# A change to a kernel

A Trainium2 kernel in raw Bass. Each change is traced through the code before it is run; then its result is given, and at the end why.

## The inputs

The reference program's inputs, by name, type and shape:

~~~text
x: float32 [8, 512, 256]
ctx_1024: float32 [8, 1601, 256]
L0_xattn_Wq: float32 [256, 256]
L0_xattn_bq: float32 [256]
L0_xattn_Wk: float32 [256, 256]
L0_xattn_bk: float32 [256]
L0_xattn_Wv: float32 [256, 256]
L0_xattn_bv: float32 [256]
L0_xattn_Wo: float32 [256, 256]
L0_xattn_bo: float32 [256]
L0_ffn_w_gate: float32 [704, 256]
L0_ffn_w_up: float32 [704, 256]
L0_ffn_w_down: float32 [256, 704]
~~~

## The kernel

This version passes the check below. Parts that the changes do not touch are left out, as marked.

~~~python
import concourse.bass as bass
from concourse import mybir
from contextlib import ExitStack
F32 = mybir.dt.float32
BF16 = mybir.dt.bfloat16
I32 = mybir.dt.int32
ALU = mybir.AluOpType
ACT = mybir.ActivationFunctionType
AX = mybir.AxisListType
B, S, E, T, H, D = 8, 512, 256, 1601, 16, 16
I = 704
NC2 = E // 128
QT = S // 128
NKT = 13
KROWS = [124, 124] + [123] * 11
KOFF = [sum(KROWS[:i]) for i in range(NKT)]
CW = [401, 400, 400, 400]
COFF = [0, 401, 801, 1201]
TP = 1602
HG = 4
NG = H // HG
STEPS = NG * NKT
NB = 16
NF = (I + 127) // 128
FW = [128] * (I // 128) + ([I % 128] if I % 128 else [])
IH = I // 2
WP = 88
WT = I // WP
K_PARTS = [0, 0, 0, 1, 1, 2]
Q_PARTS = [0, 1, 2, 0, 1, 0]
NBLK = len(K_PARTS)
MAXROW = NBLK * D
SCALE = float(D) ** -0.5
TINY = 1e-12
ROUND = 1.5 * 2.0 ** 22
EXPONENT = 0x7F800000
LN_EPS = 1e-5
G_LAST = (NG - 1) * NKT
PVT_LAST = ("pvT", NG - 1, 0)
EARLY = {38: [("ctxT", 0, 0), ("ctxT", 1, 0)], 39: [("xnT", 0, 0), ("xnT", 1, 0)], 40: [("q", 0, 0), ("ctxT", 2, 0)],
         41: [("q", 1, 0), ("ctxT", 3, 0), ("k", 0, 0)], 42: [("ctxT", 4, 0), ("ctxT", 5, 0), ("k", 1, 0)],
         43: [("ctxT", 6, 0), ("k", 2, 0)], 44: [("k", 3, 0)]}
MAX_EARLY = {50: 4, 51: 5}
PE_ORDER = [("pv", 0), ("r", 2), ("v", 0), ("r", 3), PVT_LAST, ("r", 3), ("v", 1), ("attT", 0), ("attT", 1), ("r", 3),
            ("o", 0), ("r", 3), ("o", 1), ("r", 3)] + [("v", j) for j in range(2, 7)] + [("k", c) for c in range(4)] \
    + [("xqT", 0), ("xqT", 1), ("r", 3)] + [("gu", t) for t in range(QT)]
R_PRE = sum(x[1] for x in PE_ORDER if x[0] == "r")
DVE_ORDER = [("r", 5), PVT_LAST, ("r", 6), ("o", 0), ("r", 3), ("o", 1), ("norm", 0)]
DVE_BETWEEN = []
G_SPLITS = NC2 + len(CW)
def ring_jobs(mine):
    jobs = []
    for name, key in (x[:2] for x in PE_ORDER):
        for n, width in ((("gate", 2),) if name == "gu" else ((name, 1),)):
            if n not in ("r", "pv", "pvT") and mine(n, key):
                jobs.append((n, key, width, "F" if n in ("attT", "o", "xqT", "gate") else "P"))
    return jobs
def vector_takes(name, key):
    return name == "o"
A_JOBS = ring_jobs(lambda name, key: not vector_takes(name, key))
D_JOBS = ring_jobs(vector_takes)
class Ring:
    def __init__(self, jobs):
        self.index = {(n, k): i for i, (n, k, _, _) in enumerate(jobs)}
        self.kind = [f for _, _, _, f in jobs]
        self.banks, at = [], 0
        for _, _, w, _ in jobs:
            self.banks.append((0, 1) if w == 2 else (at,))
            at = 0 if w == 2 else 1 - at
        self.n, self.n_p = len(jobs), self.kind.count("P")
    def runs(self, it, i):
        return it.kind == "loop" or self.kind[i] == ("P" if it.kind == "first" else "F")
    def value(self, it, count):
        ran = sum(self.runs(it, i) for i in range(count))
        return ran if it.kind == "first" else it.b(self.n, self.n_p - self.n + ran)
    def done(self, it, name, key):
        return self.value(it, self.index[(name, key)] + 1)
    def free(self, it, name, key):
        i = self.index[(name, key)]
        prior = [j for j in range(i) if set(self.banks[j]) & set(self.banks[i]) and self.runs(it, j)]
        return self.value(it, prior[-1] + 1) if prior else 0
    def all_done(self, it):
        return self.value(it, self.n)
A = Ring(A_JOBS)
DR = Ring(D_JOBS)
class Iteration:
    def __init__(self, kind, i, ahead):
        self.kind, self.i, self.ahead = kind, i, ahead
    def b(self, per, k):
        if isinstance(self.i, int):
            return (self.i + self.ahead) * per + k
        assert self.ahead * per + k > 0
        return self.i * per + (self.ahead * per + k)
    def f(self, per, k):
        return self.b(per, k - per)
R_MAX = HG * QT * len(CW)
R_PER_STEP = 5
NM_LAG = 3
R_MORE = {}
R_EARLY = 16
HQT_AT = (6, 11, 20, 27)
FFN_FRONT = {0: [("max", 0)], 1: [("scales", 0)], 2: [("max", 1)], 3: [("scales", 1)], 4: [("power", 0)], 5: [("magic", 0)],
             16: [("power", 2)], 17: [("magic", 2)], 23: [("power", 3)], 24: [("magic", 3)]}
FFN_BACK = {8: [("power", 1), ("magic", 1)], 12: [("max", 2), ("scales", 2)], 21: [("max", 3), ("scales", 3)]}
HQT = [[("hqT", t, half) for half in range(2)] for t in range(QT)]
def r_plan():
    stream = [("max", g, j) for g in range(NG) for j in range(R_MAX)]
    for g in range(NG):
        stream.insert(min((g + 1) * R_MAX + NM_LAG + g, len(stream)), ("nm", g, 0))
    n0 = R_MAX + 1 + R_EARLY
    before, stream = stream[:n0], stream[n0:]
    steps = []
    for n in range(G_LAST):
        g, kt = divmod(n, NKT)
        k = R_PER_STEP + R_MORE.get(n, 0)
        jobs, stream = stream[:k], stream[k:]
        for _, later, _ in jobs:
            assert n < later * NKT - 1
        if g > 0 and kt == 1:
            jobs.append(("pvT", g - 1, 0))
        steps.append(jobs)
    assert not stream
    return before, steps
R_BEFORE, R_STEPS = r_plan()
for step, count in MAX_EARLY.items():
    EARLY[step], R_BEFORE = EARLY.get(step, []) + R_BEFORE[:count], R_BEFORE[count:]
def ffn_jobs(n):
    jobs = []
    for t, at in enumerate(HQT_AT):
        if n == at:
            jobs += HQT[t]
        if n == at + 1:
            jobs.append(("down", t, 0))
    return jobs
PVT_2 = ("pvT", NG - 2, 0)
EARLY_ALL = [x for n in sorted(EARLY) for x in EARLY[n]]
R_SEQ = {"first": EARLY_ALL + R_BEFORE + [x for s in R_STEPS for x in s],
         "loop": [x for n in range(G_LAST - 1, STEPS) for x in [PVT_2] * (n == G_LAST + 1) + EARLY.get(n, [])]
         + R_BEFORE[:5] + [PVT_LAST] + R_BEFORE[5:] + [x for n, s in enumerate(R_STEPS) for x in s + ffn_jobs(n)],
         "last": [PVT_2, PVT_LAST] + [x for t in range(QT) for x in HQT[t] + [("down", t, 0)]]}
IN_FRONT = {"first": len(EARLY_ALL), "loop": len(EARLY_ALL) + 1, "last": 1}
class RRing:
    def __init__(self):
        self.index = {k: {x: i for i, x in enumerate(seq)} for k, seq in R_SEQ.items()}
        self.shift = {"first": 0, "loop": len(R_SEQ["first"]) % 3, "last": len(R_SEQ["first"]) % 3}
        assert len(R_SEQ["loop"]) % 3 == 0
        for k in ("first", "loop"):
            assert all(x[0] != "hqT" for x in R_SEQ[k][-2:])
    def bank(self, it, job):
        return (self.index[it.kind][job] + self.shift[it.kind]) % 3
    def value(self, it, ran, jobs=lambda x: True):
        n = {k: sum(map(jobs, seq)) for k, seq in R_SEQ.items()}
        return ran if it.kind == "first" else it.b(n["loop"], n["first"] - n["loop"] + ran)
    def full(self, it, job):
        return self.value(it, self.index[it.kind][job] + 1)
    def taken(self, it, job):
        def mine(x):
            return (x[0] == "hqT") == (job[0] == "hqT")
        return self.value(it, sum(map(mine, R_SEQ[it.kind][:self.index[it.kind][job] + 1])), mine)
    def before(self, it, job):
        n = self.index[it.kind][job]
        return R_SEQ[it.kind][n - 3] if n >= 3 else n - 2
RR = RRing()
GU_R = [[2, 1, 2, 1, 2, 1, 2, 2]] * 3 + [[2] * 8]
LINKS_V, LINKS_VF = 35, 41
def xattn_ffn(nc, x, ctx_in, wqT, wkT, wvT, woT, bq, bk, bv, bo, w_gate, w_up, w_down, out, scr_k, scr_q):
    es = ExitStack()
    with es:
        def sb(name, shape, dt=F32):
            return es.enter_context(nc.sbuf_tensor(name, shape, dt))
        def ps(name, shape):
            return es.enter_context(nc.psum_tensor(name, shape, F32))
        def sem(name):
            return es.enter_context(nc.semaphore(name))
        ident = sb("ident", [128, 128])
        wq, wk, wv, wo = (sb(n, [128, NC2, E]) for n in ("wq", "wk", "wv", "wo"))
        one = sb("one", [128, 1])
        bqk, bvc = sb("bqk", [128, 2, NC2]), sb("bvc", [128, NC2])
        bvl, bob = sb("bvl", [128, NC2, 128]), sb("bob", [128, E])
        wguT = sb("wguT", [128, NC2, 2 * I])
        wdT = sb("wdT", [128, NF, E])
        cin = sb("cin", [128, NKT * E])
# ... lines 183 to 187 left out
        qp = sb("qp", [128, NC2, 3, S], BF16)
        kstack = sb("kstack", [MAXROW + 3, H, TP], BF16)
        qstack = sb("qstack", [MAXROW + 3, H, S], BF16)
        vv = sb("vv", [128, NKT, H, D + 1])
        REG = 8 * 402 + 2 * S
        reg = sb("reg", [128, REG])
        prob = reg[:, 0:2 * HG * S].rearrange("p (s h n) -> p s h n", s=2, h=HG)
        hb = sb("hb", [128, 3 * I])
        attTr = reg[:, 3216:3216 + NC2 * S].rearrange("p (c n) -> p c n", c=NC2)
        hqT = cin[:, 0:NF * 128].rearrange("p (f n) -> p f n", f=NF)
        mt = [cin[:, NF * 128 + I * j:NF * 128 + I * (j + 1)] for j in range(2)]
        kx = [(hb if j < 4 else reg)[:, 402 * j:402 * j + 401] for j in range(8)]
        ht = [hb[:, I * j:I * (j + 1)] for j in range(3)] + [cin[:, NF * 128 + 2 * I:NF * 128 + 3 * I]]
        xin = sb("xin", [128, QT, E])
        xb = sb("xb", [128, QT, E])
        x1 = sb("x1", [128, QT, E])
        qx = [x1[:, 2 * j:2 * j + 2, :].rearrange("p t n -> p (t n)") for j in range(2)]
        xq = sb("xq", [128, QT * E])
        xq3 = xq[:, :].rearrange("p (t n) -> p t n", t=QT)
        mx2 = cin[:, 0:QT * E]
        att = sb("att", [128, QT, E])
        rowsT = sb("rowsT", [128, NC2, S])
        pvs = sb("pvs", [128, S])
        st6, mv = sb("st6", [128, QT, 6]), sb("mv", [128, QT, 2])
        ve, hv, rs, tmp4 = (sb(n, [128, QT]) for n in ("ve", "hv", "rs", "tmp4"))
        ax, sx, rx = (sb(n, [128, QT * E // NB]) for n in ("ax", "sx", "rx"))
        ah, sh, rh = (sb(n, [128, QT, I // NB]) for n in ("ah", "sh", "rh"))
        aw, sw, rw = (hb[:, 384 * j:384 * (j + 1)].rearrange("p (u n) -> p u n", u=3) for j in range(3))
        cmx = sb("cmx", [128, 2, HG * QT, len(CW)])
        nmx = sb("nmx", [128, 2, HG * QT])
        nmf, nmr = sb("nmf", [HG * QT, 128]), sb("nmr", [HG * QT, 128])
        nmp = sb("nmp", [HG * QT, 2, 3, 128], BF16)
        rec = sb("rec", [128, QT, HG])
        up = [ctxT[:, I * j:I * (j + 1)] for j in range(2)]
        wraw = [ctxT[0:WP, 0:WT * E], kparts[0:WP, 0:2 * WT * E].bitcast(F32),
                qp[:, :, :, :].rearrange("p m a n -> p (m a n)")[:, 0:2 * NC2 * I].bitcast(F32)]
        wtmp = cin[:, 0:WT * E]
        st = ps("st", [128, 4, S])
        rb = ps("rb", [128, 3, S])
        pvb = ps("pvb", [128, S])
        s_const, s_ones, s_w, s_wraw, s_ctx, s_x = (sem(n) for n in ("s_const", "s_ones", "s_w", "s_wraw", "s_ctx", "s_x"))
        a_full, a_free, d_full, d_free = (sem(n) for n in ("a_full", "a_free", "d_full", "d_free"))
        r_full, r_free, ra_free = sem("r_full"), sem("r_free"), sem("ra_free")
        st_full, exp_done, pv_done, pvs_done = (sem(n) for n in ("st_full", "exp_done", "pv_done", "pvs_done"))
        v_link, vf_link, w_link, g_link = (sem(n) for n in ("v_link", "vf_link", "w_link", "g_link"))
        xn_ready, xb_ready, xq_ready = (sem(n) for n in ("xn_ready", "xb_ready", "xq_ready"))
        split_v, split_g = sem("split_v"), sem("split_g")
        k_scr = [sem("k_scr0"), sem("k_scr1"), sem("k_scr2")]
        q_scr, q_stack = sem("q_scr"), [sem("q_stack0"), sem("q_stack1"), sem("q_stack_rest")]
        k_stack = [sem(f"k_stack{g}") for g in range(NG)]
        nm_row = [sem(f"nm_row{g}") for g in range(NG)]
        nmx_ready, nmp_ready = sem("nmx_ready"), sem("nmp_ready")
        h_ready, y_ready, m_ready, hq_ready, hq_v, up_full, up_free, h_done = (sem(n) for n in ("h_ready", "y_ready", "m_ready", "hq_ready", "hq_v", "up_full", "up_free", "h_done"))
# ... lines 241 to 245 left out
        def need(eng, s, value):
            if not isinstance(value, int) or value > 0:
                eng.wait_ge(s, value)
        def iterations(eng, body):
            body(Iteration("first", 0, 0))
            with eng.Fori(0, B - 1) as i:
                body(Iteration("loop", i, 1))
            body(Iteration("last", 0, B))
        def ctx_piece(j, src):
            w = sum(KROWS[2 * j:2 * j + 2])
            return cT[:, :, KOFF[2 * j]:KOFF[2 * j] + w], src.rearrange("p (c n) -> p c n", c=NC2)[:, :, 0:w]
        WJOBS = [("gu", u, c, half) for u in range(2) for c in range(NC2) for half in range(2)] \
            + [("d", p, 0, 0) for p in range(3)]
        NW = len(WJOBS)
        block = es.enter_context(nc.Block())
        @block.sync
        def _(sp):
            def loads(it):
                bi = it.i + it.ahead
                n0 = 2 * KROWS[0]
                sp.dma_start(xin[:, :, :], x[bi, :, :].rearrange("(t p) n -> p t n", p=128)).then_inc(s_x, 16)
                sp.dma_start(ctx_rows[0:KROWS[0], 0:2, :], ctx_in[bi, 0:n0, :].rearrange("(t p) n -> p t n", t=2)).then_inc(s_ctx, 16)
                sp.dma_start(ctx_rows[0:KROWS[2], 2:NKT, :], ctx_in[bi, n0:T, :].rearrange("(t p) n -> p t n", t=NKT - 2)).then_inc(s_ctx, 16)
            def body(it):
                def maxima_in(g, per=it.b):
                    sp.wait_ge(nmp_ready, per(NG, g + 1))
                    for a in range(3):
                        dst = qstack[MAXROW + a:MAXROW + a + 1, HG * g:HG * (g + 1), :]
                        sp.dma_start(dst, nmp[:, g % 2, a, :]).then_inc(nm_row[g], 16)
                if it.kind != "last":
                    if it.kind != "first":
# ... lines 277 to 285 left out
                    def parts_out(m, p0, p1, n0, n1, s):
                        sp.dma_start(scr_k[m * 128 + p0:m * 128 + p1, :, n0:n1], kp[p0:p1, :, n0:n1]).then_inc(s, 16)
                    def q_out(m):
                        sp.wait_ge(split_g, it.b(G_SPLITS, m + 1))
                        sp.dma_start(scr_q[m * 128:(m + 1) * 128, :, :], qp[:, m, :, :]).then_inc(q_scr, 16)
                        sp.wait_ge(q_scr, it.b(32, 16 * (m + 1)))
                    def stack_in(g):
                        src = scr_k.rearrange("(h i) a n -> i h a n", i=D)
                        for blk, a in enumerate(K_PARTS):
                            sp.dma_start(kstack[blk * D:(blk + 1) * D, HG * g:HG * (g + 1), 0:T],
                                         src[:, HG * g:HG * (g + 1), a, :]).then_inc(k_stack[g], 16)
                    def q_in(h0, h1, s):
                        for blk, a in enumerate(Q_PARTS):
                            sp.dma_start(qstack[blk * D:(blk + 1) * D, h0:h1, :],
                                         scr_q.rearrange("(h i) a n -> i h a n", i=D)[:, h0:h1, a, :]).then_inc(s, 16)
# ... lines 301 to 320 left out
                def weights_in():
                    sp.wait_ge(a_full, A.done(it, "v", 6))
                    for u, src in enumerate((w_gate, w_up)):
                        sp.dma_start(wraw[u].rearrange("p (t n) -> p t n", t=WT), src.rearrange("(t p) n -> p t n", p=WP)).then_inc(s_wraw, 16)
                    sp.dma_start(wraw[2].rearrange("p (t n) -> p t n", t=NC2), w_down.rearrange("(t p) n -> p t n", p=128)).then_inc(s_wraw, 16)
                def rows_out(t):
                    sp.wait_ge(r_free, RR.taken(it, ("down", t, 0)))
                    sp.dma_start(out[it.i + (it.ahead - 1), t * 128:(t + 1) * 128, :], x1[:, t, :]).then_inc(s_out, 16)
                if it.kind == "last":
# ... lines 330 to 340 left out
        def _(pe):
            mm = nc.tensor.matmul
            def body(it):
                def a_begin(name, key):
                    need(pe, a_free, A.free(it, name, key))
                    return [st[:, n, :] for n in A.banks[A.index[(name, key)]]]
                def d_begin(name, key):
                    need(pe, d_free, DR.free(it, name, key))
                    return [st[:, 2 + n, :] for n in DR.banks[DR.index[(name, key)]]]
                def rows_T(bank, c, rows):
                    for t in range(QT):
                        last = nc.tensor.transpose(bank[:, t * 128:(t + 1) * 128], rows[:, t, c * 128:(c + 1) * 128], ident[:, :])
                    return last
                def transposed(name, c, rows):
                    bank, = a_begin(name, c)
                    rows_T(bank, c, rows).then_inc(a_full, 1)
                def attT(c):
                    if c == 0:
                        pe.wait_ge(r_free, RR.taken(it, PVT_LAST))
                    transposed("attT", c, att)
                def xqT(c):
                    if c == 0:
                        pe.wait_ge(xq_ready, it.f(1, 1))
                    transposed("xqT", c, xq3)
                def o(p):
                    if p == 0:
                        pe.wait_ge(a_free, A.done(it, "attT", 1))
                    bank, = d_begin("o", p)
                    for t in range(2):
                        rows = slice((2 * p + t) * 128, (2 * p + t + 1) * 128)
                        for c in range(NC2):
                            last = mm(bank[:, t * E:(t + 1) * E], attTr[:, c, rows], wo[:, c, :], start=(t == 0 and c == 0), stop=(c == NC2 - 1), skip_group_check=True)
                    last.then_inc(d_full, 1)
                def early(kind, j, o):
                    if kind == "xnT":
                        if j == 0:
                            pe.wait_ge(xn_ready, it.b(1, 1))
                        return rows_T(o, j, xq3)
                    if kind == "ctxT":
                        if j == 0:
                            pe.wait_ge(s_ctx, it.b(32, 32))
                        for kt in range(2 * j, min(2 * j + 2, NKT)):
                            for c in range(NC2):
                                w = KROWS[kt]
                                off = c * E + KOFF[kt] - KOFF[2 * j]
                                last = nc.tensor.transpose(o[:, off:off + w], ctx_rows[0:w, kt, c * 128:(c + 1) * 128], ident[0:w, 0:w])
                        return last
                    if kind == "q":
                        if j == 0:
                            if it.kind == "first":
                                pe.wait_ge(s_w, 11 * 16)
                            pe.wait_ge(r_free, RR.taken(it, ("xnT", 1, 0)))
                        for c in range(NC2):
                            last = mm(o, wq[:, c, j * 128:(j + 1) * 128], rowsT[:, c, :], start=(c == 0), stop=(c == NC2 - 1))
                        return last
                    w = CW[j]
                    piece = min(n for n in range(7) if (KOFF + [T] * 2)[2 * n + 2] >= COFF[j] + w)
                    pe.wait_ge(r_free, RR.taken(it, ("ctxT", piece, 0)))
                    return k_piece(0, j, o)
                def k_piece(m, n, bank):
                    w = CW[n]
                    for c in range(NC2):
                        last = mm(bank[:, 0:w], wk[:, c, m * 128:(m + 1) * 128], cT[:, c, COFF[n]:COFF[n] + w], start=(c == 0), stop=(c == NC2 - 1))
                    return last
                def k(n):
                    bank, = a_begin("k", n)
                    k_piece(1, n, bank).then_inc(a_full, 1)
                def v_rows(j):
                    if j == 0:
                        pe.wait_ge(r_free, RR.taken(it, ("ctxT", 6, 0)))
                    bank, = a_begin("v", j)
                    for kt in range(2 * j, min(2 * j + 2, NKT)):
                        w = KROWS[kt]
                        for c in range(NC2):
                            last = mm(bank[0:w, (kt % 2) * E:(kt % 2 + 1) * E], cT[:, c, KOFF[kt]:KOFF[kt] + w], wv[:, c, :],
                                      start=(kt % 2 == 0 and c == 0), stop=(c == NC2 - 1), skip_group_check=True)
                    last.then_inc(a_full, 1)
                def gate_up(t, fill):
# ... lines 419 to 421 left out
                    for name, full, first in (("gate", a_full, 0), ("up", up_full, I)):
# ... lines 423 to 430 left out
                        for half in range(2):
                            for c in range(NC2):
                                last = mm(banks[half][:, 0:IH], rowsT[:, c, t * 128:(t + 1) * 128],
                                          wguT[:, c, first + half * IH:first + (half + 1) * IH], start=(c == 0), stop=(c == NC2 - 1))
                                if half == 1 and c == 1:
                                    last.then_inc(full, 1)
                                fill(GU_R[t][n])
                                n += 1
                def r_job(job):
                    kind, g, j = job
                    prior = RR.before(it, job)
                    if isinstance(prior, tuple):
                        pe.wait_ge(ra_free if prior[0] == "hqT" else r_free, RR.taken(it, prior))
                    elif it.kind != "first":
                        pe.wait_ge(r_free, RR.value(it, prior, lambda x: x[0] != "hqT"))
                    o = rb[:, RR.bank(it, job), :]
                    if kind in ("xnT", "ctxT", "q", "k"):
                        last = early(kind, g, o)
                    elif kind == "max":
                        u, n2 = divmod(j, len(CW))
                        hd, t = HG * g + u // QT, u % QT
                        if j == 0:
                            pe.wait_ge(k_stack[g], it.b(NBLK * 16, NBLK * 16))
                            if g < 3:
                                pe.wait_ge(q_stack[g], it.b(NBLK * 16, NBLK * 16))
                        last = mm(o[:, 0:CW[n2]], qstack[0:MAXROW, hd, t * 128:(t + 1) * 128],
                                  kstack[0:MAXROW, hd, COFF[n2]:COFF[n2] + CW[n2]], start=True, stop=True)
                    elif kind == "nm":
                        pe.wait_ge(nmx_ready, it.b(NG, g + 1))
                        last = nc.tensor.transpose(o[0:HG * QT, 0:128], nmx[:, g % 2, :], ident[:, :])
                    elif kind == "hqT":
                        if j == 0 and it.kind == "last":
                            pe.wait_ge(hq_v if g % 2 else hq_ready, g // 2 + 1 if g % 2 else it.f(QT, g // 2 + 1))
                        elif j == 0:
                            pe.wait_ge(hq_ready, it.f(QT, g + 1))
                        for n, f in enumerate(range(4 * j, min(4 * j + 4, NF))):
                            last = nc.tensor.transpose(o[0:FW[f], n * 128:(n + 1) * 128], ht[g][:, f * 128:f * 128 + FW[f]], ident[:, :])
                    elif kind == "down":
                        pe.wait_ge(ra_free, RR.taken(it, ("hqT", g, 1)))
                        for f in range(NF):
                            last = mm(o[:, 0:E], hqT[0:FW[f], f, :], wdT[0:FW[f], f, :], start=(f == 0), stop=(f == NF - 1))
                    else:
                        pe.wait_ge(pvs_done, it.f(NG, g + 1) if g >= NG - 2 else it.b(NG, g + 1))
                        for t in range(QT):
                            last = nc.tensor.transpose(o[:, t * 128:(t + 1) * 128], pvs[:, t * 128:(t + 1) * 128], ident[:, :])
                    last.then_inc(r_full, 1)
                def scores(n, pair, per):
                    g, kt = divmod(n, NKT)
                    job = 2 * n + pair
                    if n == 0:
                        need(pe, a_free, A.all_done(it))
                        need(pe, d_free, DR.all_done(it))
                        if it.kind == "loop":
                            pe.wait_ge(up_free, it.f(QT, QT))
                    else:
                        pe.wait_ge(exp_done, per(2 * STEPS, job - 1))
                    if kt == 0 and pair == 0:
                        pe.wait_ge(nm_row[g], per(48, 48))
                    for h in range(2):
                        hd = HG * g + 2 * pair + h
                        last = mm(st[0:KROWS[kt], 2 * pair + h, :], kstack[:, hd, KOFF[kt]:KOFF[kt] + KROWS[kt]], qstack[:, hd, :], start=True, stop=True)
                    last.then_inc(st_full, 1)
                def weighted(n, per):
                    g, kt = divmod(n, NKT)
                    w = KROWS[kt]
                    if kt == 0:
                        need(pe, pvs_done, per(NG, g))
                    if n == 0:
                        pe.wait_ge(a_free, A.done(it, "v", 6))
                    pe.wait_ge(exp_done, per(2 * STEPS, 2 * n + 2))
                    for h in range(HG):
                        last = mm(pvb[32 * h:32 * h + D + 1, :], vv[0:w, kt, HG * g + h, :], prob[0:w, n % 2, h, :], start=(kt == 0), stop=(kt == NKT - 1))
                    last.then_inc(pv_done, 1)
                def step(n, per, jobs):
                    scores(n, 0, per)
                    for job in jobs[0:2]:
                        r_job(job)
                    scores(n, 1, per)
                    for job in jobs[2:4]:
                        r_job(job)
                    if n:
                        weighted(n - 1, per)
                    for job in jobs[4:]:
                        r_job(job)
# ... lines 515 to 531 left out
                def fill(n):
                    for _ in range(min(n, len(todo))):
                        r_job(todo.pop(0))
# ... lines 535 to 586 left out
        def _(act):
            def body(it):
                def a_take(name, key):
                    act.wait_ge(a_full, A.done(it, name, key))
                    return [st[:, n, :] for n in A.banks[A.index[(name, key)]]]
                def take_output(g):
                    if g == NG - 2:
                        act.wait_ge(r_full, RR.value(it, 0))
                    elif g:
                        act.wait_ge(r_full, RR.full(it, ("pvT", g - 1, 0)))
                    elif it.kind != "first":
                        act.wait_ge(r_full, RR.full(it, PVT_LAST))
                    act.wait_ge(pv_done, (it.f if g >= NG - 2 else it.b)(STEPS, NKT * (g + 1)))
                    nc.scalar.copy(pvs[:, :], pvb[:, :]).then_inc(pvs_done, 1)
                def k_take(n):
                    if n == 0:
                        act.wait_ge(k_scr[0], it.b(64, 64))
                        act.wait_ge(k_scr[1], it.b(16, 16))
                    src, = a_take("k", n)
                    w = CW[n]
                    nc.scalar.activation(kx[4 + n][:, 0:w], src[:, 0:w], ACT.Identity, bias=bqk[:, 1, 1:2])
                    nc.scalar.activation(kp[:, 0, COFF[n]:COFF[n] + w], src[:, 0:w], ACT.Identity, bias=bqk[:, 1, 1:2]).then_inc(a_free, 1)
                def v_take(j):
                    src, = a_take("v", j)
                    for kt in range(2 * j, min(2 * j + 2, NKT)):
                        w = KROWS[kt]
                        last = nc.scalar.copy(vv[0:w, kt, :, 0:D], src[0:w, (kt % 2) * E:(kt % 2 + 1) * E].rearrange("p (h d) -> p h d", h=H))
                    last.then_inc(a_free, 1)
                def rows_take(name):
                    def take(c):
                        src, = a_take(name, c)
                        nc.scalar.copy((attTr if name == "attT" else rowsT)[:, c, :], src).then_inc(a_free, 1)
                    return take
                def silu(t):
                    a_take("gate", t)
                    nc.scalar.activation(ht[t].rearrange("p (h n) -> p h n", h=2), st[:, 0:2, 0:IH], ACT.Silu).then_inc(a_free, 1)
                    act.wait_ge(up_full, it.f(QT, t + 1))
                    if t >= 2:
                        act.wait_ge(h_done, it.f(QT, t - 1))
                    nc.scalar.copy(up[t % 2].rearrange("p (h n) -> p h n", h=2), st[:, 2:4, 0:IH]).then_inc(up_free, 1)
                def hqT_take(t):
                    if t:
                        act.wait_ge(r_full, RR.full(it, ("down", t - 1, 0)))
                    for job in HQT[t]:
                        src = rb[:, RR.bank(it, job), :]
                        act.wait_ge(r_full, RR.full(it, job))
                        if job[2] == 0:
                            nc.scalar.copy(hqT[:, 0:4, :], src.rearrange("p (f n) -> p f n", f=4)).then_inc(ra_free, 1)
                        else:
                            nc.scalar.copy(hqT[:, 4, :], src[:, 0:128])
                            nc.scalar.copy(hqT[0:FW[5], 5, :], src[0:FW[5], 128:256]).then_inc(ra_free, 1)
                def exps(n, per):
                    for pair in range(2):
                        act.wait_ge(st_full, per(2 * STEPS, 2 * n + pair + 1))
                        if pair == 0:
                            need(act, pv_done, per(STEPS, n - 1))
                        kt = n % NKT
                        nc.scalar.activation(prob[0:KROWS[kt], n % 2, 2 * pair:2 * pair + 2, :], st[0:KROWS[kt], 2 * pair:2 * pair + 2, :],
                                             ACT.Exp, scale=SCALE).then_inc(exp_done, 1)
# ... lines 646 to 683 left out
        def _(dve):
# ... lines 685 to 687 left out
            def body(it):
                count = {"v": 0, "f": 0, "w": 0}
                def link(ins, which="v"):
                    count[which] += 1
                    s, value = {"v": (v_link, lambda n: it.b(LINKS_V, n)), "f": (vf_link, lambda n: it.f(LINKS_VF, n)),
                                "w": (w_link, lambda n: n)}[which]
                    ins.then_inc(s, 1)
                    dve.wait_ge(s, value(count[which]))
                def row_norm(src, dst, which):
                    for t in range(QT):
# ... lines 698 to 713 left out
                def block_max(vals, amax, which):
                    link(v.tensor_reduce(amax, vals.rearrange("p (a c) -> p a c", c=NB), op=ALU.max, axis=AX.X, apply_absolute_value=True), which)
                def scales(amax, sc, rc, which):
                    link(v.tensor_scalar(sc, amax, 1.0 / 6.0, TINY, ALU.mult, ALU.max), which)
                    link(v.reciprocal(rc, sc), which)
                    return v.tensor_scalar(rc, rc, 1.0 - 2.0 ** -24, None, ALU.mult)
                def blocks(ap):
                    return ap.rearrange("p (a c) -> p a c", c=NB)
                def over(sc, n):
                    return sc.unsqueeze(2).to_broadcast([sc.shape[0], n, NB])
                def power(vals, m, which):
                    link(v.tensor_scalar(m.bitcast(I32), vals.bitcast(I32), EXPONENT, None, ALU.bitwise_and), which)
                def magic(m):
                    return v.tensor_scalar(m, m, 1.0, ROUND, ALU.max, ALU.mult)
                def quantize(vals, m, amax, sc, rc, which, between=lambda: None):
                    n = vals.shape[-1] // NB
                    block_max(vals, amax, which)
                    link(scales(amax, sc, rc, which), which)
                    between()
                    link(v.tensor_tensor(blocks(vals), blocks(vals), over(rc, n), ALU.mult), which)
                    between()
                    power(vals, m, which)
                    link(magic(m), which)
                    between()
                    link(v.tensor_tensor(vals, vals, m, ALU.add), which)
# ... lines 739 to 742 left out
                def d_take(name, key):
                    dve.wait_ge(d_full, DR.done(it, name, key))
                    return [st[:, 2 + n, :] for n in DR.banks[DR.index[(name, key)]]]
                def split(full, parts, w):
                    link(v.tensor_tensor(full, full, parts[:, 0, 0:w], ALU.subtract))
                    link(v.tensor_copy(parts[:, 1, 0:w], full))
                    v.tensor_tensor(parts[:, 2, 0:w], full, parts[:, 1, 0:w], ALU.subtract).then_inc(split_v, 1)
                def r_job(job):
                    kind, g, j = job
                    src = rb[:, RR.bank(it, job), :]
                    dve.wait_ge(r_full, RR.full(it, job))
                    if kind == "xnT":
                        v.tensor_copy(rowsT[:, g, :], src).then_inc(r_free, 1)
                    elif kind == "ctxT":
                        v.tensor_copy(*ctx_piece(g, src)).then_inc(r_free, 1)
                    elif kind == "q":
                        if g == 0:
                            if it.kind == "first":
                                dve.wait_ge(s_w, 11 * 16)
                            need(dve, q_scr, it.b(32, 0))
                        v.tensor_scalar(qx[g], src, bqk[:, 0, g:g + 1], None, ALU.add)
                        v.tensor_scalar(qp[:, g, 0, :], src, bqk[:, 0, g:g + 1], None, ALU.add).then_inc(r_free, 1)
                    elif kind == "k":
                        if g == 0:
                            need(dve, k_scr[2], it.b(16, 0))
                        w = CW[g]
                        full, parts = kx[g][:, 0:w], kp[:, :, COFF[g]:COFF[g] + w]
                        v.tensor_scalar(full, src[:, 0:w], bqk[:, 1, 0:1], None, ALU.add)
                        v.tensor_scalar(parts[:, 0, :], src[:, 0:w], bqk[:, 1, 0:1], None, ALU.add).then_inc(r_free, 1)
                        dve.wait_ge(r_free, RR.taken(it, job))
                        split(full, parts, w)
                    elif kind == "max":
                        u, n2 = divmod(j, len(CW))
                        v.tensor_reduce(cmx[:, g % 2, u, n2:n2 + 1], src[:, 0:CW[n2]], op=ALU.max, axis=AX.X).then_inc(r_free, 1)
                        if j == R_MAX - 1:
                            dve.wait_ge(r_free, RR.taken(it, job))
                            v.tensor_reduce(nmx[:, g % 2, :], cmx[:, g % 2, :, :], op=ALU.max, axis=AX.X, negate=True).then_inc(nmx_ready, 1)
                    elif kind == "nm":
                        if g >= 2:
                            dve.wait_ge(nm_row[g - 2], it.b(48, 48))
                        else:
                            need(dve, nm_row[g + 2], it.b(48, 0))
                        parts = nmp[:, g % 2, :, :]
                        v.tensor_copy(nmf[:, :], src[0:HG * QT, 0:128]).then_inc(r_free, 1)
                        dve.wait_ge(r_free, RR.taken(it, job))
                        link(v.tensor_copy(parts[:, 0, :], nmf[:, :]))
                        link(v.tensor_tensor(nmr[:, :], nmf[:, :], parts[:, 0, :], ALU.subtract))
                        link(v.tensor_copy(parts[:, 1, :], nmr[:, :]))
                        v.tensor_tensor(parts[:, 2, :], nmr[:, :], parts[:, 1, :], ALU.subtract).then_inc(nmp_ready, 1)
                    elif kind == "down":
                        v.tensor_tensor(x1[:, g, :], x1[:, g, :], src[:, 0:E], ALU.add).then_inc(r_free, 1)
                    else:
                        o4 = src.rearrange("p (t h d) -> p t h d", t=QT, h=HG)
                        if job == PVT_2:
                            dve.wait_ge(r_free, RR.value(it, 0, lambda x: x[0] != "hqT"))
                        elif g or it.kind != "first":
                            dve.wait_ge(r_free, RR.taken(it, ("pvT", g - 1, 0) if g else PVT_LAST))
                        link(v.reciprocal(rec[:, :, :], o4[:, :, :, D]), "f" if g >= NG - 2 else "v")
                        v.tensor_tensor(att[:, :, HG * D * g:HG * D * (g + 1)].rearrange("p t (h d) -> p t h d", h=HG), o4[:, :, :, 0:D],
                                        rec[:, :, :].unsqueeze(3).to_broadcast([128, QT, HG, D]), ALU.mult).then_inc(r_free, 1)
                if it.kind != "last":
                    dve.wait_ge(s_x, it.b(16, 16))
                    row_norm(xin, xq3, "v").then_inc(xn_ready, 1)
                for job in R_SEQ[it.kind][:IN_FRONT[it.kind]]:
                    r_job(job)
                todo = list(R_BEFORE if it.kind != "last" else [])
                def take_r(n=1):
                    for _ in range(min(n, len(todo))):
                        r_job(todo.pop(0))
                def residual(p):
                    if p == 0:
                        dve.wait_ge(xb_ready, it.f(1, 1))
                        if it.kind == "loop":
                            dve.wait_ge(split_g, it.b(G_SPLITS, NC2))
                    src, = d_take("o", p)
                    v.tensor_tensor(x1[:, 2 * p:2 * p + 2, :], src.rearrange("p (t n) -> p t n", t=2), xb[:, 2 * p:2 * p + 2, :], ALU.add).then_inc(d_free, 1)
                if it.kind == "first":
                    dve.wait_ge(bo_full, 1)
                    v.tensor_tensor(bob[:, :], bob[:, :], st[:, 0, 0:E], ALU.add).then_inc(bo_ready, 1)
                def step(item):
                    name, key = item[:2] if item else (None, None)
                    if name == "r":
                        take_r(key)
                    elif name == "pvT" and it.kind != "first":
                        r_job(item)
                    elif name == "o" and it.kind != "first":
                        residual(key)
                    elif name == "norm" and it.kind != "first":
                        dve.wait_ge(d_free, DR.done(it, "o", 1))
                        link(row_norm(x1, xq3, "f"), "f")
                for item in DVE_ORDER:
                    step(item)
                between = list(DVE_BETWEEN)
# ... lines 836 to 839 left out
                def h_tile(t):
                    dve.wait_ge(up_free, it.f(QT, t + 1))
                    v.tensor_tensor(ht[t], ht[t], up[t % 2], ALU.mult).then_inc(h_done, 1)
                def ffn_steps(steps):
                    for what, t in steps:
                        if what == "max":
                            dve.wait_ge(h_done, it.f(QT, t + 1))
                            block_max(ht[t], ah[:, t, :], "f")
                        elif what == "scales":
                            scales(ah[:, t, :], sh[:, t, :], rh[:, t, :], "f").then_inc(h_ready, 1)
                        elif what == "power":
                            made = t if it.kind == "loop" else t // 2
                            dve.wait_ge(y_ready, it.f(QT, made + 1))
                            if t >= 2:
                                dve.wait_ge(hq_ready, it.f(QT, t - 1 if it.kind == "loop" else made))
                            power(ht[t], mt[t % 2], "f")
                        else:
                            magic(mt[t % 2]).then_inc(m_ready, 1)
                take_r(len(todo))
                if it.kind != "last":
                    def weight_scales(u):
                        w, p = wraw[u], (WP, WP, 128)[u]
                        k = w.shape[-1] // NB
                        dve.wait_ge(s_wraw, 48)
                        block_max(w, aw[0:p, u, 0:k], "w")
                        scales(aw[0:p, u, 0:k], sw[0:p, u, 0:k], rw[0:p, u, 0:k], "w").then_inc(ws_ready, 1)
                    def weight_powers(u):
                        w, p = wraw[u], (WP, WP, 128)[u]
                        dve.wait_ge(wy_ready, u + 1)
                        if u:
                            dve.wait_ge(wq_done, u)
                        power(w, wtmp[0:p, 0:w.shape[-1]], "w")
                        magic(wtmp[0:p, 0:w.shape[-1]]).then_inc(wm_ready, 1)
                    weight_steps = {5: (weight_scales, 0), 6: (weight_scales, 1), 7: (weight_scales, 2),
                                    10: (weight_powers, 0), 18: (weight_powers, 1), 26: (weight_powers, 2)}
                    for n in range(G_LAST):
                        if it.kind == "first" and n in weight_steps:
                            step, u = weight_steps[n]
                            step(u)
                        if it.kind == "loop":
                            ffn_steps(FFN_FRONT.get(n, []))
                        for job in R_STEPS[n]:
                            r_job(job)
                        if it.kind == "loop":
                            ffn_steps(FFN_BACK.get(n, []))
                            for job in ffn_jobs(n):
                                if job[0] == "down":
                                    r_job(job)
                    if it.kind == "loop":
                        dve.wait_ge(s_out, it.f(QT * 16, QT * 16))
                    assert count["v"] == LINKS_V, count
                else:
                    def whole(t):
                        quantize(ht[t], mt[t % 2], ah[:, t, :], sh[:, t, :], rh[:, t, :], "f").then_inc(hq_v, 1)
                    for t in (0, 1):
                        h_tile(2 * t)
                        ffn_steps([("max", 2 * t), ("scales", 2 * t)])
                        h_tile(2 * t + 1)
                        if t == 0:
                            ffn_steps([("power", 0), ("magic", 0)])
                            dve.wait_ge(h_done, it.f(QT, 2))
                            whole(1)
                    ffn_steps([("power", 2), ("magic", 2)])
                    dve.wait_ge(h_done, it.f(QT, QT))
                    whole(3)
                    for t in range(QT):
# ... lines 906 to 910 left out
        def _(pool):
# ... lines 912 to 917 left out
            pool.wait_ge(s_const, 1)
            g_.memset(kstack[MAXROW:MAXROW + 3, :, :].bitcast(F32), 1.0 + 2.0 ** -23 * 0x3F80).then_inc(g_link, 1)
            pool.wait_ge(s_w, 11 * 16)
            pool.wait_ge(g_link, 3)
# ... lines 922 to 924 left out
            def body(it):
                if it.kind != "last":
                    def x_bias():
                        pool.wait_ge(s_x, it.b(16, 16))
                        if it.kind != "first":
                            pool.wait_ge(d_free, DR.done(it, "o", 1))
                        else:
                            pool.wait_ge(bo_ready, 1)
                        g_.tensor_tensor(xb[:, :, :], xin[:, :, :], bob[:, :].unsqueeze(1).to_broadcast([128, QT, E]), ALU.add).then_inc(xb_ready, 1)
                    work = [(m, qx[m], qp[:, m, :, :]) for m in range(NC2)] \
                        + [(n, kx[4 + n][:, 0:w], kp[:, :, COFF[n]:COFF[n] + w]) for n, w in enumerate(CW)]
                    for n, (key, full, parts) in enumerate(work):
                        if n == NC2:
                            x_bias()
                        if n < NC2:
                            pool.wait_ge(r_free, RR.taken(it, ("q", key, 0)))
                        else:
                            pool.wait_ge(a_free, A.done(it, "k", key))
# ... lines 943 to 948 left out
                    def wblocks(ap):
                        return ap.rearrange("p (a c) -> p a c", c=NB)
# ... lines 951 to 963 left out
                    def blocks(ap):
                        return ap.rearrange("p (a c) -> p a c", c=NB)
                    def over(sc):
                        return sc.unsqueeze(2).to_broadcast([128, I // NB, NB])
                    def scaled(t, n):
                        pool.wait_ge(h_ready, it.f(QT, n + 1))
                        g_.tensor_tensor(blocks(ht[t]), blocks(ht[t]), over(rh[:, t, :]), ALU.mult).then_inc(y_ready, 1)
                    def rounded(t, n):
                        y, m = ht[t], mt[t % 2]
                        pool.wait_ge(m_ready, it.f(QT, n + 1))
                        g_.tensor_tensor(y, y, m, ALU.add).then_inc(q_step, 1)
                        pool.wait_ge(q_step, it.f(2 * QT, 2 * n + 1))
                        g_.tensor_tensor(y, y, m, ALU.subtract).then_inc(q_step, 1)
                        pool.wait_ge(q_step, it.f(2 * QT, 2 * n + 2))
                        g_.tensor_tensor(blocks(y), blocks(y), over(sh[:, t, :]), ALU.mult).then_inc(hq_ready, 1)
# ... lines 979 to 985 left out
_INS = [("x", "x"), ("ctx_in", "ctx_1024"), ("wqT", "L0_xattn_Wq"), ("wkT", "L0_xattn_Wk"), ("wvT", "L0_xattn_Wv"), ("woT", "L0_xattn_Wo"),
        ("bq", "L0_xattn_bq"), ("bk", "L0_xattn_bk"), ("bv", "L0_xattn_bv"), ("bo", "L0_xattn_bo"),
        ("w_gate", "L0_ffn_w_gate"), ("w_up", "L0_ffn_w_up"), ("w_down", "L0_ffn_w_down")]
def kernel(**inputs):
# ... lines 990 to 995 left out
    for name, key in _INS:
# ... lines 997 to 999 left out
        args.append(nc.dram_tensor(name, a.shape, _mybir.dt.from_np(a.dtype), kind="ExternalInput").ap())
    out = nc.dram_tensor("out", (B, S, E), _mybir.dt.float32, kind="ExternalOutput").ap()
    scr_k = nc.dram_tensor("scr_k", (E, 3, T), _mybir.dt.bfloat16, kind="Internal").ap()
    scr_q = nc.dram_tensor("scr_q", (E, 3, S), _mybir.dt.bfloat16, kind="Internal").ap()
# ... lines 1004 to 1007 left out
~~~

## The check

Each version is built for the chip and then run in the instruction-level simulator with its race detector on. The run must end, and the outputs must be finite and agree with the reference within bounds. A version can fail by a data race, a semaphore race, a deadlock, NaN or inf, wrong values, a read of memory that it has not written, or a refusal by the build. The simulator fills memory that was never written with NaN and refuses most reads of bytes that still belong to an earlier tile.

## Change 1, to the kernel above

~~~diff
--- before.py
+++ after.py
@@ -40,12 +40,13 @@
 EARLY = {38: [("ctxT", 0, 0), ("ctxT", 1, 0)], 39: [("xnT", 0, 0), ("xnT", 1, 0)], 40: [("q", 0, 0), ("ctxT", 2, 0)],
          41: [("q", 1, 0), ("ctxT", 3, 0), ("k", 0, 0)], 42: [("ctxT", 4, 0), ("ctxT", 5, 0), ("k", 1, 0)],
          43: [("ctxT", 6, 0), ("k", 2, 0)], 44: [("k", 3, 0)]}
-MAX_EARLY = {50: 4, 51: 5}
-PE_ORDER = [("pv", 0), ("r", 2), ("v", 0), ("r", 3), PVT_LAST, ("r", 3), ("v", 1), ("attT", 0), ("attT", 1), ("r", 3),
-            ("o", 0), ("r", 3), ("o", 1), ("r", 3)] + [("v", j) for j in range(2, 7)] + [("k", c) for c in range(4)] \
+MAX_EARLY = {50: 3, 51: 4}
+PE_ORDER = [("pv", 0), ("r", 2), ("v", 0), ("r", 2), PVT_LAST, ("r", 2), ("v", 1), ("attT", 0), ("attT", 1), ("r", 3),
+            ("o", 0), ("r", 2), ("o", 1), ("r", 3)] + [("v", j) for j in range(2, 7)] + [("k", c) for c in range(4)] \
     + [("xqT", 0), ("xqT", 1), ("r", 3)] + [("gu", t) for t in range(QT)]
 R_PRE = sum(x[1] for x in PE_ORDER if x[0] == "r")
-DVE_ORDER = [("r", 5), PVT_LAST, ("r", 6), ("o", 0), ("r", 3), ("o", 1), ("norm", 0)]
+DVE_ORDER = [x for x in PE_ORDER[:PE_ORDER.index(("o", 1)) + 1] if x[0] in ("r", "pvT", "o")] + [("norm", 0)]
+R_FRONT = sum(x[1] for x in PE_ORDER[:PE_ORDER.index(PVT_LAST)] if x[0] == "r")
 DVE_BETWEEN = []
 G_SPLITS = NC2 + len(CW)
 def ring_jobs(mine):
@@ -93,13 +94,18 @@
         return self.i * per + (self.ahead * per + k)
     def f(self, per, k):
         return self.b(per, k - per)
-R_MAX = HG * QT * len(CW)
-R_PER_STEP = 5
-NM_LAG = 3
+BANK = 512
+FULL = T // BANK
+REST = T - FULL * BANK
+R_HEAD = QT * FULL + 1
+R_MAX = HG * R_HEAD
+R_PER_STEP = 4
+NM_LAG = 2
 R_MORE = {}
-R_EARLY = 16
-HQT_AT = (6, 11, 20, 27)
-FFN_FRONT = {0: [("max", 0)], 1: [("scales", 0)], 2: [("max", 1)], 3: [("scales", 1)], 4: [("power", 0)], 5: [("magic", 0)],
+R_EARLY = 14
+HQT_AT = (7, 11, 20, 27)
+FFN_AMONG = {27: [("max", 0)], 26: [("scales", 0)]}
+FFN_FRONT = {1: [("max", 1)], 2: [("scales", 1)], 4: [("power", 0)], 5: [("magic", 0)],
              16: [("power", 2)], 17: [("magic", 2)], 23: [("power", 3)], 24: [("magic", 3)]}
 FFN_BACK = {8: [("power", 1), ("magic", 1)], 12: [("max", 2), ("scales", 2)], 21: [("max", 3), ("scales", 3)]}
 HQT = [[("hqT", t, half) for half in range(2)] for t in range(QT)]
@@ -136,7 +142,7 @@
 EARLY_ALL = [x for n in sorted(EARLY) for x in EARLY[n]]
 R_SEQ = {"first": EARLY_ALL + R_BEFORE + [x for s in R_STEPS for x in s],
          "loop": [x for n in range(G_LAST - 1, STEPS) for x in [PVT_2] * (n == G_LAST + 1) + EARLY.get(n, [])]
-         + R_BEFORE[:5] + [PVT_LAST] + R_BEFORE[5:] + [x for n, s in enumerate(R_STEPS) for x in s + ffn_jobs(n)],
+         + R_BEFORE[:R_FRONT] + [PVT_LAST] + R_BEFORE[R_FRONT:] + [x for n, s in enumerate(R_STEPS) for x in s + ffn_jobs(n)],
          "last": [PVT_2, PVT_LAST] + [x for t in range(QT) for x in HQT[t] + [("down", t, 0)]]}
 IN_FRONT = {"first": len(EARLY_ALL), "loop": len(EARLY_ALL) + 1, "last": 1}
 class RRing:
@@ -161,7 +167,7 @@
         n = self.index[it.kind][job]
         return R_SEQ[it.kind][n - 3] if n >= 3 else n - 2
 RR = RRing()
-GU_R = [[2, 1, 2, 1, 2, 1, 2, 2]] * 3 + [[2] * 8]
+GU_R = [[1, 2, 1, 2, 1, 1, 2, 1]] * 3 + [[2] * 8]
 LINKS_V, LINKS_VF = 35, 41
 def xattn_ffn(nc, x, ctx_in, wqT, wkT, wvT, woT, bq, bk, bv, bo, w_gate, w_up, w_down, out, scr_k, scr_q):
     es = ExitStack()
@@ -213,7 +219,7 @@
         ax, sx, rx = (sb(n, [128, QT * E // NB]) for n in ("ax", "sx", "rx"))
         ah, sh, rh = (sb(n, [128, QT, I // NB]) for n in ("ah", "sh", "rh"))
         aw, sw, rw = (hb[:, 384 * j:384 * (j + 1)].rearrange("p (u n) -> p u n", u=3) for j in range(3))
-        cmx = sb("cmx", [128, 2, HG * QT, len(CW)])
+        cmx = sb("cmx", [128, 2, HG * QT, FULL + 1])
         nmx = sb("nmx", [128, 2, HG * QT])
         nmf, nmr = sb("nmf", [HG * QT, 128]), sb("nmr", [HG * QT, 128])
         nmp = sb("nmp", [HG * QT, 2, 3, 128], BF16)
@@ -447,14 +453,15 @@
                     if kind in ("xnT", "ctxT", "q", "k"):
                         last = early(kind, g, o)
                     elif kind == "max":
-                        u, n2 = divmod(j, len(CW))
-                        hd, t = HG * g + u // QT, u % QT
+                        h, piece = divmod(j, R_HEAD)
+                        hd = HG * g + h
                         if j == 0:
                             pe.wait_ge(k_stack[g], it.b(NBLK * 16, NBLK * 16))
                             if g < 3:
                                 pe.wait_ge(q_stack[g], it.b(NBLK * 16, NBLK * 16))
-                        last = mm(o[:, 0:CW[n2]], qstack[0:MAXROW, hd, t * 128:(t + 1) * 128],
-                                  kstack[0:MAXROW, hd, COFF[n2]:COFF[n2] + CW[n2]], start=True, stop=True)
+                        t, n = divmod(piece, FULL)
+                        for t, k0, w, at in [(t, n * BANK, BANK, 0)] if piece < R_HEAD - 1 else [(t, FULL * BANK, REST, t * REST) for t in range(QT)]:
+                            last = mm(o[:, at:at + w], qstack[0:MAXROW, hd, t * 128:(t + 1) * 128], kstack[0:MAXROW, hd, k0:k0 + w], start=True, stop=True)
                     elif kind == "nm":
                         pe.wait_ge(nmx_ready, it.b(NG, g + 1))
                         last = nc.tensor.transpose(o[0:HG * QT, 0:128], nmx[:, g % 2, :], ident[:, :])
@@ -772,14 +779,19 @@
                         dve.wait_ge(r_free, RR.taken(it, job))
                         split(full, parts, w)
                     elif kind == "max":
-                        u, n2 = divmod(j, len(CW))
-                        v.tensor_reduce(cmx[:, g % 2, u, n2:n2 + 1], src[:, 0:CW[n2]], op=ALU.max, axis=AX.X).then_inc(r_free, 1)
+                        h, piece = divmod(j, R_HEAD)
+                        t, n = divmod(piece, FULL)
+                        if piece < R_HEAD - 1:
+                            v.tensor_reduce(cmx[:, g % 2, h * QT + t, n:n + 1], src, op=ALU.max, axis=AX.X).then_inc(r_free, 1)
+                        else:
+                            v.tensor_reduce(cmx[:, g % 2, h * QT:(h + 1) * QT, FULL], src[:, 0:QT * REST].rearrange("p (t n) -> p t n", t=QT),
+                                            op=ALU.max, axis=AX.X).then_inc(r_free, 1)
                         if j == R_MAX - 1:
                             dve.wait_ge(r_free, RR.taken(it, job))
                             v.tensor_reduce(nmx[:, g % 2, :], cmx[:, g % 2, :, :], op=ALU.max, axis=AX.X, negate=True).then_inc(nmx_ready, 1)
                     elif kind == "nm":
                         if g >= 2:
-                            dve.wait_ge(nm_row[g - 2], it.b(48, 48))
+                            dve.wait_ge(nm_row[g - 2], it.b(NBLK * 16, NBLK * 16))
                         else:
                             need(dve, nm_row[g + 2], it.b(48, 0))
                         parts = nmp[:, g % 2, :, :]
@@ -855,7 +867,10 @@
                             power(ht[t], mt[t % 2], "f")
                         else:
                             magic(mt[t % 2]).then_inc(m_ready, 1)
-                take_r(len(todo))
+                while todo:
+                    if it.kind == "loop":
+                        ffn_steps(FFN_AMONG.get(len(todo), []))
+                    take_r()
                 if it.kind != "last":
                     def weight_scales(u):
                         w, p = wraw[u], (WP, WP, 128)[u]
~~~

### Trace

1. The hunks, in order.
 - `MAX_EARLY`, `PE_ORDER`: fewer "r" jobs at each place. `DVE_ORDER` is derived from `PE_ORDER`, and `R_FRONT` is new.
 - `R_MAX`, `R_PER_STEP`, `NM_LAG`, `R_EARLY`: maxima are cut into pieces of 512 keys plus one tail piece per head.
 - `HQT_AT`, `FFN_AMONG`, `FFN_FRONT`: hqT of tile 0 one step later; max and scales of tile 0 move into the drain of `todo`.
 - `R_SEQ["loop"]`: PVT_LAST sits at `R_FRONT`.
 - `GU_R`: smaller fills.
 - `cmx`: last dimension `FULL + 1`.
 - PE "max": new shapes in a bank of `rb`.
 - DVE "max": new reduces into `cmx`.
 - DVE "nm": the wait on `nm_row[g - 2]` gets new numbers.
 - The DVE drain of `todo` becomes a loop.

2. Does the plan still build? FULL = 1601 // 512 = 3, REST = 65, R_HEAD = 13, R_MAX = 52. The stream has 4 * 52 + 4 = 212 jobs, with nm at positions 54, 107, 160 and 211. n0 = 52 + 1 + 14 = 67, leaving 145 jobs for 39 steps of 4, which is room for 156, so `assert not stream` holds. `assert n < later * NKT - 1`: nm 1 is at (107 - 67) // 4 = step 10 < 12; nm 2 at 93 // 4 = step 23 < 25; nm 3 at 144 // 4 = step 36 < 38. All hold.

3. Does the ring length divide by 3? EARLY has 15 jobs, and MAX_EARLY adds 7, giving 22. R_BEFORE keeps 60. R_STEPS has 145 + 2 pvT = 147. The loop sequence is 1 + 22 + 60 + 1 + 147 + 12 = 243, divisible by 3. The first sequence is 229, shift 1. The last two jobs are not hqT. Printed assertions pass.

4. Do PE and DVE take jobs in the sequence's order? Before PVT_LAST, PE runs 2 + 2 = 4 jobs, R_FRONT = 4, and the derived DVE order takes 2 + 2 before its pvT. DVE then takes 2, 3, o 0, 2, o 1, norm: 11 jobs before the norm. PE has 14 before `xqT`; its 14th needs the slot three entries back, the 11th, which is taken before the norm. No cycle here. After 17 jobs, 43 remain for fills of 33 + 16 = 49. The consumer lines of `gate_up` are partly left out, but the count covers the jobs.

5. Can `FFN_AMONG` block? After DVE_ORDER, `todo` is 60 - 11 = 49, barring the left-out lines 836-839, so 27 and 26 are both passed. At 27 DVE has taken 33 jobs. PE's gate/up of tile 0 ends at 17 + 11 = 28 jobs, so `h_done` for tile 0 needs no job beyond those taken. The producer of `h_done` in the loop is left out; nothing printed shows a cycle. The number of "f" links is unchanged, since the two items are moved and not added.

6. Are the new PE operands legal? Pieces 0 to 11 write `o[:, 0:512]`, 2048 bytes, exactly one bank. Keys end at 1536. Piece 12 writes four ranges of 65 columns at 0, 65, 130 and 195, ending at 260, within one bank; keys run 1536 to 1601 = T. Each matmul is start and stop. The Trainium skill's PSUM page says a first matmul clears the written bits of the bank and not its data; each range is finished by one matmul, so no later accumulation loses its sum. Values stay.

7. Do the DVE reduces cover `cmx`? Full pieces t, n write `cmx[:, g % 2, h * 4 + t, n]` with n 0 to 2. The tail reads 260 columns as [128, 4, 65] and writes column 3 for four rows. All 16 rows × 4 columns of a group are written before `j == 51`, where `dve.wait_ge(r_free, RR.taken(it, job))` precedes the reduce into `nmx`. `src` for the full piece is a whole 512-column bank. Size of `cmx` is unchanged, since len(CW) was 4.

8. Does nm 0 precede its data? `nmx_ready` for group 0 comes from job 51; nm 0 is at position 54, after two maxima of group 1. PE waits `nmx_ready >= 1`, and DVE reaches job 51 without needing job 54. This closes.

9. The nm wait: `dve.wait_ge(nm_row[g - 2], it.b(NBLK * 16, NBLK * 16))`. Who increments `nm_row[0]`? In `maxima_in`, `for a in range(3)` issues a DMA each with `.then_inc(nm_row[g], 16)`: 48 per call. PE counts the same way with `pe.wait_ge(nm_row[g], per(48, 48))`, and the DVE sibling branch uses `it.b(48, 0)`. NBLK = len(K_PARTS) = 6, so the new wait is b(96, 96).

10. By hand in the first iteration: i = 0, ahead = 0, so the value is 0 * 96 + 96 = 96. nm 2 falls in step 23. By then `maxima_in(0)` has given `nm_row[0]` 48. Could a second call for group 0 come anyway? `maxima_in(0)` waits `nmp_ready >= per(4, 1)`, which for the next batch is 5. `nmp_ready` is raised once per nm on DVE; nm 0 and nm 1 have made it 2. Values 3 to 5 need nm 2 itself and later DVE work. The call sites are left out, but a second call within one batch would break PE's 48-per-batch count only in the sense of passing early, and nothing in the diff adds such a call.

11. What follows? DVE stops at nm 2. `r_free` stops rising, so PE's next-but-few r job waits on its slot. Even apart from that, scores of group 2 need `nm_row[2] >= 48`, which needs the third `nmp_ready`. PE, ScalarE and the sync queue then all wait. The simulation cannot end.

12. Does something fail sooner? The reduced r counts, the bank rotation and the matmul shapes closed above. The moved FFN items run only in the loop iteration, which is never reached. The only earlier activity of a new kind is the maxima of groups 0 to 2, ordered by `r_full` and `r_free`.

13. Weighing: the wait for 96 on a semaphore that receives 48 per batch is met on every schedule, in the first batch at step 23. The forecast is a hang of DVE at nm of group 2, with the other engines queued behind it.

Verdict before the run: it deadlocks (chance of passing: 2 in 100).

### Result

The version deadlocked.

~~~text
DeadlockException: Deadlock detected!
simulate(): machine quiescent with 56 timeline(s) still parked — deadlock:
  core 0 I-1092: parked on SemWait { wait: SyncWait { sync_type: semaphore, id: 111, ant_name: Some("r_free"), wait_mode: sem_ge_imm, wait_value: Some(177), wait_reg: None }, receive_overhead_ns: 29 }
  core 0 I-141: parked on SemWait { wait: SyncWait { sync_type: semaphore, id: 142, ant_name: Some("nmp_ready"), wait_mode: sem_ge_imm, wait_value: Some(3), wait_reg: None }, receive_overhead_ns: 0 }
  core 0 I-4019: parked on SemWait { wait: SyncWait { sync_type: semaphore, id: 113, ant_name: Some("st_full"), wait_mode: sem_ge_imm, wait_value
~~~

## Trying a fix

Steps 9 to 11 found it. PE's `r_free` 177 is taken(nm 2), index 176; the sync queue's `nmp_ready` 3 is `maxima_in(2)`. The `st_full` entry is cut. The DVE wait must count 48 per batch; no other printed `nm_row` wait has the slip.

~~~diff
--- before.py
+++ after.py
@@ -792,5 +792,5 @@
                     elif kind == "nm":
                         if g >= 2:
-                            dve.wait_ge(nm_row[g - 2], it.b(NBLK * 16, NBLK * 16))
+                            dve.wait_ge(nm_row[g - 2], it.b(48, 48))
                         else:
                             need(dve, nm_row[g + 2], it.b(48, 0))
~~~

Three DMAs of 16 give 48 per batch, so nm 2 and nm 3 proceed once the rows of groups 0 and 1 have been copied out, and `nmp` is still protected. No count or space changes. The risk left is in the loop iteration, hidden until now: the moved tile 0 items, the smaller fills and the left-out lines. The printed job counts close, so passing is likely. Chance of passing: 92 in 100.

The patched version passed the check.

The run confirms that a count of 48 ends the deadlock and that the rest of the change, loop iteration included, passes in the simulator; the patched version was not run on a chip. The patch cures the fault, adds no order beyond what the kernel had before, and keeps every other hunk. The printed messages do not show the parked DVE wait itself; that the one changed line ends the deadlock is what ties the hang to it. The moved FFN items of tiles 0 and 1 and the smaller fills passed only together with the rest, so no run tested them alone.

## Why change 1 failed

The deciding rule is the code's arithmetic: a wait above every count that can be reached before it never ends. `NBLK * 16` fits `k_stack`, which gets one DMA per block; `nm_row` gets one per part of `nmp`. Before the change `it.b(48, 48)` matched that supply and held the write into `nmp[:, g % 2]` until the three DMAs of group g - 2 had landed. A chip would hang too (not run).

The trace in hindsight. The forecast was right. Steps 9 and 10 decided it: 48 supplied, 96 asked, and a next-batch call out of reach.

Step 1 is false: "fewer "r" jobs at each place". `PE_ORDER` went from 2, 3, 3, 3, 3, 3, 3 to 2, 2, 2, 3, 2, 3, 3, so only three places shrank.

Step 12 is false: "the maxima of groups 0 to 2". Of the 160 stream jobs before nm 2, two are nm, leaving 158 maxima; 156 fill groups 0 to 2, so two of group 3 also come first.

Step 7 is loose where it has all of `cmx` written "before `j == 51`": job 51 is itself the tail piece of the last head and writes four of those entries. The wait on `r_free` and the reduce into `nmx` follow that write, so its conclusion stands.

Step 5 leaned on left-out lines for `h_done` and lines 836-839, and step 10 on unseen call sites. The patched version shows in the simulator that the new schedule ends and its values agree. No second fault appeared.

To carry over. When an edit rewrites a semaphore threshold, add up every increment which that very semaphore can receive before the wait must pass, and compare the sum with the threshold: here three DMAs give 48 in the first batch, while `NBLK * 16` is 96.
